# A change to a kernel

A Trainium2 kernel in Tile for eight cores. Each change is traced through the code before it is run; then its result is given, and at the end why.

## The inputs

From the reference program:

~~~python
kernel_name = 'mk_vit_tower_d1_tok_img2048_r4_af148f'
~~~

The reference program's inputs, by name, type and shape, before any split over the cores:

~~~text
x: bfloat16 [8, 256, 64, 2]
L0_tok_log_dt: bfloat16 [256]
L0_tok_log_w_real: bfloat16 [256, 64]
L0_tok_w_imag: bfloat16 [256, 64]
L0_attn_w_q: bfloat16 [512, 2048]
L0_attn_w_k: bfloat16 [512, 512]
L0_attn_w_v: bfloat16 [512, 512]
L0_attn_w_o: bfloat16 [2048, 512]
L0_ffn_select_weight: bfloat16 [8, 512, 8]
L0_ffn_select_mean_diff: bfloat16 [8, 512]
L0_ffn_imp_center: bfloat16 [8]
L0_ffn_imp_slope: bfloat16 [8]
L0_ffn_lora_update: bfloat16 [8, 512, 8]
L0_ffn_lora_degen: bfloat16 [8, 512, 8]
L0_ffn_bias_w: bfloat16 [8, 512]
L0_ffn_debias_w: bfloat16 [8, 512]
~~~

## The kernel

This version passes the check below.

~~~python
import numpy as np
import ml_dtypes
import concourse.bass as bass
import concourse.tile as tile
from concourse import mybir
from concourse.libnrt import PhysicalAddress, get_dma_mask_from_physical, logical_to_physical_core_id
BF = mybir.dt.bfloat16
F32 = mybir.dt.float32
ACT = mybir.ActivationFunctionType
ALU = mybir.AluOpType
AX = mybir.AxisListType
ET = mybir.EngineType
MAGIC = 12582912.0
TWO_PI = 6.283185
def input_shard_spec():
    ax = ("core_a", "core_b", "hbm")
    return {
        "x": (None, ax, None, None),
        "L0_tok_log_dt": (ax,),
        "L0_tok_log_w_real": (ax, None),
        "L0_tok_w_imag": (ax, None),
    }
def bc(ap, axis, n):
    ap = ap.unsqueeze(axis)
    shape = list(ap.shape)
    shape[axis] = n
    return ap.broadcast_to(shape)
def host_consts():
    p = np.arange(128)
    ident = np.eye(128, dtype=np.float32)
    mask = np.where(p[None, :] > p[:, None], np.float32(-1e30), np.float32(0.0))
    mask = np.concatenate([np.zeros((128, 128), np.float32), mask], axis=1)
    ones = np.ones((128, 128), np.float32)
    d = p % 64
    inv = 1.0 / 10000.0 ** (np.arange(0, 128, 2, dtype=np.float64) / 128)
    ang = np.arange(256)[None, :] * inv[d][:, None]
    cos, sin = np.cos(ang), np.sin(ang)
    sgn = np.where(p < 64, 1.0, -1.0)[:, None]
    sc = 1.0 / np.sqrt(128.0)
    sin_s = sin * sgn
    blob = np.concatenate([ident, ones, mask, cos * sc, sin_s * sc, cos, sin], axis=1)
    r = p % 2
    ph = np.zeros((128, 6), np.float64)
    ph[:, 0] = np.where(r == 0, 0.25, 0.0)
    ph[:, 1] = np.where(r == 0, 0.5, 0.25)
    ph[:, 2] = 0.25
    ph[:, 3] = 0.0
    ph[:, 4] = np.where(r == 0, 0.25, 0.5)
    ph[:, 5] = np.where(r == 0, 0.5, -0.25)
    lvec = np.concatenate([np.arange(16) * 8.0, np.arange(8), np.arange(4) * 128.0])
    f = np.zeros((128, 64), np.float64)
    f[:, 0:28] = lvec[None, :]
    f[:, 28:34] = ph
    f[:, 34:40] = ph * TWO_PI
    f[:, 40] = 1e-5
    f[:, 41] = np.float64(TWO_PI) * 0.25
    f[:, 42:50] = 2.0 ** (100 - 28 * np.arange(8))[None, :]
    perm = np.zeros((128, 128), np.float32)
    perm[p ^ 1, p] = np.where(r == 0, -1.0, 1.0)
    blob = np.concatenate([ident, perm, blob[:, 128:]], axis=1)
    return blob.astype(ml_dtypes.bfloat16), f.astype(np.float32)
def kernel(tc, ins, outs):
    nc = tc.nc
    out = outs[0]
    V, S, G, T, SY = nc.vector, nc.scalar, nc.gpsimd, nc.tensor, nc.sync
    x, log_dt, lwr, wim = ins["x"], ins["L0_tok_log_dt"], ins["L0_tok_log_w_real"], ins["L0_tok_w_imag"]
    wq, wk, wv, wo = (ins["L0_attn_w_" + c] for c in "qkvo")
    fsel, fmean, fcen, fslo, fupd, fdeg, fbias, fdeb = (
        ins["L0_ffn_" + n] for n in ("select_weight", "select_mean_diff", "imp_center", "imp_slope",
                                     "lora_update", "lora_degen", "bias_w", "debias_w"))
    cb_np, cf_np = host_consts()
    cb_d = nc.inline_tensor(cb_np)
    cf_d = nc.inline_tensor(cf_np)
    groups = [list(range(8))]
    with (
        tc.sbuf_pool(name="w", bufs=1) as wp,
        tc.sbuf_pool(name="wk", bufs=2) as kp,
        tc.sbuf_pool(name="xs", bufs=8) as xp_,
        tc.sbuf_pool(name="pk", bufs=3) as pk,
        tc.sbuf_pool(name="nsp", bufs=3) as nsp,
        tc.psum_pool(name="sc", bufs=4) as psc,
        tc.psum_pool(name="pt", bufs=1) as ppt,
        tc.psum_pool(name="po", bufs=1) as ppo,
        tc.psum_pool(name="acc", bufs=2) as pac,
    ):
        S.preload_act_table_set("natural_log_exp_and_others")
        ldt = wp.tile([32, 1], BF, name="ldt")
        wrw = wp.tile([32, 64], BF, name="wrw")
        wiw = wp.tile([32, 64], BF, name="wiw")
        xt = wp.tile([128, 2, 128], BF, name="xt")
        cf = wp.tile([128, 64], F32, name="cf")
        cb0 = wp.tile([128, 384], BF, name="cb0")
        cb = wp.tile([128, 1280], BF, name="cb")
        SY.dma_start(out=ldt[:], in_=log_dt[:].unsqueeze(1))
        SY.dma_start(out=wrw[:], in_=lwr[:, :])
        SY.dma_start(out=wiw[:], in_=wim[:, :])
        SY.dma_start(out=cf[:], in_=cf_d[:, :])
        SY.dma_start(out=xt[:], in_=x[:, :, :, :].flatten().rearrange("(t p f) -> p t f", t=2, p=128))
        SY.dma_start(out=cb0[:], in_=cb_d[:, 0:384])
        ident, perm, ones = (cb0[:, 128 * i:128 * i + 128] for i in range(3))
        maskb = cb[:, 0:256]
        cosk, sink, cosq, sinq = (cb[:, 256 + 256 * i:512 + 256 * i] for i in range(4))
        eps = cf[:, 40:41]
        wk_s = wp.tile([128, 4, 512], BF, name="wk_s")
        wv_s = wp.tile([128, 4, 512], BF, name="wv_s")
        wq_s = wp.tile([128, 4, 2048], BF, name="wq_s")
        wo_s = wp.tile([128, 16, 512], BF, name="wo_s")
        SY.dma_start(out=wk_s[:], in_=wk.rearrange("(b p) d -> p b d", p=128))
        SY.dma_start(out=cb[:], in_=cb_d[:, 384:1664])
        SY.dma_start(out=wv_s[:], in_=wv.rearrange("(b p) d -> p b d", p=128))
        for i in range(4):
            SY.dma_start(out=wq_s[:, i, :], in_=wq[128 * i:128 * i + 128, :])
        wf = wp.tile([128, 4, 144], BF, name="wf")
        dg = wp.tile([128, 4, 8, 9], BF, name="dg")
        md = wp.tile([24, 512], BF, name="md")
        rhs72 = wp.tile([72, 512], BF, name="rhs72")
        cs = wp.tile([1, 16], BF, name="cs")
        G.memset(wf[:, :, 72:144], 0.0)
        wfs = wf[:, :, 0:64].rearrange("p b (n s) -> p b n s", n=8)
        wfu = wf[:, :, 72:144].rearrange("p b (n s) -> p b n s", n=8)
        SY.dma_start(out=md[0:8, :], in_=fmean[:, :])
        SY.dma_start(out=md[8:16, :], in_=fdeb[:, :])
        SY.dma_start(out=md[16:24, :], in_=fbias[:, :])
        SY.dma_start(out=cs[:, 0:8], in_=fcen[:].unsqueeze(0))
        SY.dma_start(out=cs[:, 8:16], in_=fslo[:].unsqueeze(0))
        with nc.allow_non_contiguous_dma("ffn weights"):
            for b in range(4):
                sl = slice(128 * b, 128 * b + 128)
                SY.dma_start(out=wfs[:, b], in_=fsel[:, sl, :].rearrange("n p s -> p n s"))
                SY.dma_start(out=wfu[:, b, :, 0:8], in_=fupd[:, sl, :].rearrange("n p s -> p n s"))
        mt = wp.tile([128, 4, 24], BF, name="mt")
        pr = wp.tile([128, 4, 144], BF, name="pr")
        csb = wp.tile([128, 24], F32, name="csb")
        kc = wp.tile([128, 144], F32, name="kc")
        wm = wp.tile([128, 144], F32, name="wm")
        wc = wp.tile([128, 4, 144], BF, name="wc")
        order = tc.manual_schedule(engines={ET.PE, ET.DVE, ET.Activation, ET.Pool})
        order.__enter__()
        w1cm = tc.sbuf_pool(name="w1", bufs=1)
        w1 = w1cm.__enter__()
        identf = w1.tile([32, 32], F32, name="identf")
        G.memset(identf[:], 0.0)
        G.affine_select(out=identf[:], in_=identf[:], pattern=[[-1, 32]], compare_op=ALU.not_equal, fill=1.0,
                        base=0, channel_multiplier=1)
        dt_ = w1.tile([32, 1], F32, name="dt_")
        en = w1.tile([32, 64], F32, name="en")
        S.activation(out=dt_[:], in_=ldt[:], func=ACT.Exp)
        S.activation(out=en[:], in_=wrw[:], func=ACT.Exp)
        nat = w1.tile([32, 4, 64, 2], F32, name="nat")
        w2 = w1.tile([32, 64], F32, name="w2")
        w3 = w1.tile([32, 64], F32, name="w3")
        V.tensor_scalar(nat[:, 1], bc(en[:], 2, 2), dt_[:], -1.0, ALU.mult, ALU.mult)
        V.tensor_scalar(nat[:, 0], bc(wiw[:], 2, 2), dt_[:], 1.0 / (2.0 * np.pi), ALU.mult, ALU.mult)
        G.tensor_tensor(w2[:], en[:], en[:], ALU.mult)
        G.tensor_tensor(w3[:], wiw[:], wiw[:], ALU.mult)
        G.tensor_tensor(w2[:], w2[:], w3[:], ALU.add)
        tps = [(psc, "s")] * 4
        tq = w1.tile([128, 4, 32], F32, name="tq")
        def nat_t(i, eng):
            pool_, tag_ = tps[i]
            tp = pool_.tile([128, 32], F32, name=f"tp{i}", tag=tag_)
            T.transpose(tp[:], nat[:, i].rearrange("h n r -> h (n r)"), identf[:])
            if eng is S:
                S.copy(tq[:, i, :], tp[:])
            else:
                eng.tensor_copy(tq[:, i, :], tp[:])
        nat_t(1, V)
        nat_t(0, V)
        lvec = cf[:, 0:28]
        tt = w1.tile([128, 28, 32], F32, name="tt")
        ee = w1.tile([128, 28, 32], BF, name="ee")
        aa = w1.tile([128, 28, 32], F32, name="aa")
        er_t = w1.tile([128, 32], F32, name="er_t")
        er = er_t[:]
        kk = w1.tile([128, 2, 28, 32], F32, name="kk")
        dd = w1.tile([128, 2, 28, 32], F32, name="dd")
        ss = w1.tile([128, 2, 28, 32], BF, name="ss")
        tab = w1.tile([128, 2, 28, 32], BF, name="tab")
        rng = [(0, 16), (0, 16), (16, 24), (16, 24), (24, 28), (24, 28)]
        def scaled(dst, i, lo, hi, eng):
            eng.tensor_tensor(dst[:, lo:hi, :], bc(tq[:, i, :], 1, hi - lo), bc(lvec[:, lo:hi], 2, 32), ALU.mult)
        def trig(*gs):
            for g in gs:
                lo, hi = rng[g]
                V.tensor_scalar(kk[:, g % 2, lo:hi, :], tt[:, lo:hi, :], cf[:, 28 + g:29 + g], MAGIC, ALU.add, ALU.add)
            for g in gs:
                lo, hi = rng[g]
                V.scalar_tensor_tensor(dd[:, g % 2, lo:hi, :], kk[:, g % 2, lo:hi, :], MAGIC, tt[:, lo:hi, :],
                                       ALU.subtract, ALU.subtract)
        def sin(g):
            lo, hi = rng[g]
            return S.activation(out=ss[:, g % 2, lo:hi, :], in_=dd[:, g % 2, lo:hi, :], func=ACT.Sin,
                                scale=-TWO_PI, bias=cf[:, 34 + g:35 + g])
        scaled(tt, 0, 0, 16, V)
        scaled(aa, 1, 16, 28, G)
        scaled(aa, 1, 0, 16, V)
        scaled(tt, 0, 16, 28, G)
        S.activation(out=er, in_=tq[:, 1, :], func=ACT.Exp)
        S.activation(out=w3[:], in_=w2[:], func=ACT.Ln)
        S.activation(out=w2[:], in_=w3[:], func=ACT.Exp, scale=-1.0)
        S.activation(out=ee[:, 16:28, :], in_=aa[:, 16:28, :], func=ACT.Exp)
        S.activation(out=ee[:, 0:16, :], in_=aa[:, 0:16, :], func=ACT.Exp)
        G.tensor_tensor(nat[:, 2], bc(en[:], 2, 2), bc(w2[:], 2, 2), ALU.mult)
        G.tensor_tensor(nat[:, 3], bc(wiw[:], 2, 2), bc(w2[:], 2, 2), ALU.mult)
        trig(0)
        trig(2, 3)
        trig(4, 5)
        sin(0)
        sin(2)
        z1 = w1.tile([128, 6, 32], F32, name="z1")
        S.activation(out=z1[:, 0, :], in_=dd[:, 0, 17, :], func=ACT.Sin, scale=-TWO_PI, bias=cf[:, 36:37])
        sin(3)
        S.activation(out=z1[:, 1, :], in_=dd[:, 1, 17, :], func=ACT.Sin, scale=-TWO_PI)
        nat_t(2, S)
        nat_t(3, S)
        xps = [ppt.tile([128, 256], BF, name="xps0", tag="pt"), psc.tile([128, 256], BF, name="xps1", tag="s")]
        xdup = w1.tile([128, 2, 2, 64, 2], BF, name="xdup")
        xd = w1.tile([128, 2, 256], BF, name="xd")
        xv = xt[:].rearrange("p t (n r) -> p t n r", r=2)
        for comp in range(2):
            G.tensor_copy(xdup[:, comp], bc(xv[:, :, :, comp], 3, 2))
            for ti in range(2):
                T.transpose(xps[comp][:, 128 * ti:128 * ti + 128],
                            xdup[:, comp, ti].rearrange("p n r -> p (n r)"), ident)
        V.tensor_tensor(tab[:, 0, 0:16, :], ss[:, 0, 0:16, :], ee[:, 0:16, :], ALU.mult)
        xvp = ppo.tile([128, 16, 32], F32, name="xvp", tag="po")
        T.matmul(xvp[:], perm, tab[:, 0, 0:16, :], start=True, stop=True)
        V.tensor_tensor(tab[:, :, 16:24, :], ss[:, :, 16:24, :], bc(ee[:, 16:24, :], 1, 2), ALU.mult)
        sin(4)
        sin(5)
        S.copy(tab[:, 1, 0:16, :], xvp[:])
        for comp in range(2):
            S.copy(xd[:, comp, :], xps[comp][:])
        S.preload_act_table_set("natural_log_exp_and_others")
        NQ = 4
        HQ = 32 // NQ
        zab = [[w1.tile([128, 16, 8, HQ], BF, name=f"z{v}{hh}") for hh in range(NQ)] for v in range(2)]
        def zprod(v, hh):
            hs = slice(HQ * hh, HQ * hh + HQ)
            (G if (v, hh) in ((0, 3), (1, 3), (1, 2)) else V).tensor_tensor(zab[v][hh][:], bc(tab[:, v, 0:16, hs], 2, 8), bc(tab[:, v, 16:24, hs], 1, 16), ALU.mult)
        zprod(0, NQ - 1)
        zprod(1, NQ - 1)
        zprod(1, 2)
        V.tensor_tensor(z1[:, 3, :], z1[:, 0, :], er, ALU.mult)
        V.scalar_tensor_tensor(z1[:, 4, :], z1[:, 1, :], 2.0, er, ALU.mult, ALU.mult)
        V.tensor_scalar(z1[:, 3, :], z1[:, 3, :], -1.0, 2.0, ALU.add, ALU.mult)
        zprod(0, 0)
        fr = w1.tile([128, 4, 32], F32, name="fr")
        V.tensor_tensor(fr[:, 0:2, :], bc(z1[:, 3, :], 1, 2), tq[:, 2:4, :], ALU.mult)
        V.tensor_tensor(fr[:, 2:4, :], bc(z1[:, 4, :], 1, 2), tq[:, 2:4, :], ALU.mult)
        V.tensor_tensor(tab[:, :, 24:28, :], ss[:, :, 24:28, :], bc(ee[:, 24:28, :], 1, 2), ALU.mult)
        fq = w1.tile([128, 2, 32], BF, name="fq")
        V.tensor_tensor(fq[:, 0, :], fr[:, 3, :], fr[:, 0, :], ALU.subtract)
        V.scalar_tensor_tensor(fq[:, 1, :], fr[:, 2, :], -1.0, fr[:, 1, :], ALU.mult, ALU.subtract)
        zprod(1, 0)
        g1 = w1.tile([128, 2, 4, 32], BF, name="g1")
        g2 = w1.tile([128, 2, 4, 32], BF, name="g2")
        gg = w1.tile([128, 2, 4, 32], BF, name="gg")
        V.tensor_tensor(g1[:], tab[:, :, 24:28, :], bc(bc(fq[:, 0, :], 1, 4), 1, 2), ALU.mult)
        V.tensor_tensor(g2[:], tab[:, :, 24:28, :], bc(bc(fq[:, 1, :], 1, 4), 1, 2), ALU.mult)
        V.tensor_tensor(gg[:, 0], g1[:, 0], g2[:, 1], ALU.add)
        V.tensor_tensor(gg[:, 1], g1[:, 1], g2[:, 0], ALU.subtract)
        r1 = w1.tile([128, 8, 4, 32], BF, name="r1")
        r2 = w1.tile([128, 8, 4, 32], BF, name="r2")
        xdv = xd[:].rearrange("p k (c h) -> p k c h", c=8)
        send = wp.tile([128, 8, 4, 32], BF, name="send")
        wps = pac.tile([128, 384], F32, name="wps", tag="acc")
        def rprod(hs):
            V.tensor_tensor(r1[:, :, :, hs], bc(xdv[:, 0, :, hs], 2, 4), bc(gg[:, 0, :, hs], 1, 8), ALU.mult)
            V.tensor_tensor(r2[:, :, :, hs], bc(xdv[:, 1, :, hs], 2, 4), bc(gg[:, 1, :, hs], 1, 8), ALU.mult)
            V.tensor_tensor(r1[:, :, :, hs], r1[:, :, :, hs], r2[:, :, :, hs], ALU.add)
        rprod(slice(0, 16))
        zprod(0, 1)
        zprod(1, 1)
        rprod(slice(16, 32))
        zprod(0, 2)
        for hh in (0, 1, 3, 2):
            pool_, tag_ = tps[hh]
            ps = pool_.tile([128, HQ, 32], F32, name=f"s1_{hh}", tag=tag_)
            for h in range(HQ):
                rhs = r1[:, :, :, HQ * hh + h].rearrange("p c b -> p (c b)")
                for v in range(2):
                    T.matmul(ps[:, h, :], zab[v][hh][:, :, :, h].rearrange("p i j -> p (i j)"), rhs,
                             start=(v == 0), stop=(v == 1))
            if hh == 2:
                mps = ppt.tile([128, 4, 24], BF, name="mps", tag="pt")
                for b in range(4):
                    T.transpose(mps[:, b, :], md[:, 128 * b:128 * b + 128], ident[0:24, 0:24])
                V.tensor_scalar(mt[:], mps[:], -1.0, None, ALU.mult)
                for _ in range(5):
                    T.matmul(wps[:], ident, cb0[:], start=True, stop=True)
            S.copy(send[:, :, :, HQ * hh:HQ * hh + HQ], ps[:].rearrange("p h (c b) -> p c b h", c=8))
        order.__exit__(None, None, None)
        w1cm.__exit__(None, None, None)
        xr = wp.tile([128, 8, 128], BF, name="xr")
        with tc.collective(replica_groups=groups, shared_outs=[xr[:]], sems=1) as cc:
            (recv,) = cc.sems
            inc = cc.remote_dma_broadcast_einops(xr[:], send[:].rearrange("p c b h -> p c (b h)"),
                                                 remote_sem=recv, rearrange="R p S f -> S p R f")
            cc.wait_inc(recv, inc, acquire=[xr[:]])
        xrv = xr[:].rearrange("p r (b h) -> p r b h", b=4)
        xrb = xr[:].rearrange("p r (b h) -> p b r h", b=4)
        xm = wp.tile([128, 4, 256], BF, name="xm")
        sq = wp.tile([128, 4, 256], BF, name="sq")
        xc = wp.tile([128, 4, 256], BF, name="xc")
        s1 = psc.tile([128, 256], F32, name="ln_s1", tag="s")
        for b in range(4):
            T.matmul(s1[:], ones, xrv[:, :, b, :], start=(b == 0), stop=(b == 3))
        first = None
        for b in range(4):
            i_ = V.scalar_tensor_tensor(xm[:, b, :].rearrange("p (r h) -> p r h", r=8),
                                        s1[:].rearrange("p (r h) -> p r h", r=8), -1.0 / 512, xrb[:, b],
                                        ALU.mult, ALU.add)
            first = first or i_
            S.activation(out=sq[:, b, :], in_=xm[:, b, :], func=ACT.Square)
        G.tensor_copy(xc[:].rearrange("p b (r h) -> p b r h", r=8), xrb)
        def after_a2a(ins_):
            tc.add_manual_dep(ins_.ins, first.ins.name, mybir.DependencyInfo(
                mybir.DependencyClass.Sync, mybir.DependencyReason.DATA), reason="load behind the exchange")
        for i in range(4):
            after_a2a(SY.dma_start(out=wo_s[:, 4 * i:4 * i + 4, :],
                                   in_=wo[512 * i:512 * i + 512, :].rearrange("(b p) d -> p b d", p=128)))
            with nc.allow_non_contiguous_dma("ffn weights"):
                after_a2a(SY.dma_start(out=dg[:, i, :, 0:8],
                                       in_=fdeg[:, 128 * i:128 * i + 128, :].rearrange("n p s -> p n s")))
        prs = pr[:, :, 0:64].rearrange("p b (n s) -> p b n s", n=8)
        pru = pr[:, :, 72:144].rearrange("p b (n s) -> p b n s", n=8)
        G.tensor_scalar(wf[:, :, 64:72], mt[:, :, 0:8], 2.0, None, ALU.mult)
        for b in range(4):
            G.tensor_tensor(prs[:, b], wfs[:, b], bc(mt[:, b, 0:8], 2, 8), ALU.mult)
            G.tensor_tensor(pru[:, b], wfu[:, b], bc(mt[:, b, 8:16], 2, 9), ALU.mult)
        G.tensor_tensor(pr[:, :, 64:72], mt[:, :, 0:8], mt[:, :, 0:8], ALU.mult)
        lpcm = tc.sbuf_pool(name="late", bufs=1)
        lp = lpcm.__enter__()
        kT = lp.tile([128, 4, 256], BF, name="kT")
        kR = lp.tile([128, 4, 128], BF, name="kR")
        qA = [lp.tile([128, 2, 128], BF, name=f"qA{i}") for i in range(8)]
        qC = [lp.tile([128, 2, 128], BF, name=f"qC{i}") for i in range(8)]
        qB = [lp.tile([128, 2, 128], BF, name=f"qB{i}") for i in range(8)]
        v_s = [lp.tile([128, 512], BF, name=f"v{i}") for i in range(2)]
        def proj_mm(w, col0):
            ps = psc.tile([128, 2, 256], F32, name="pj", tag="s")
            for j in range(2):
                for b in range(4):
                    T.matmul(ps[:, j, :], w[:, b, col0 + 128 * j:col0 + 128 * j + 128], xm[:, b, :],
                             start=(b == 0), stop=(b == 3))
            xs = xp_.tile([128, 2, 256], BF, name="rp_x")
            S.copy(xs[:], ps[:])
            return xs
        order = tc.manual_schedule(engines={ET.PE, ET.DVE, ET.Activation, ET.Pool})
        order.__enter__()
        wps = psc.tile([128, 384], F32, name="wps2", tag="s")
        for _ in range(2):
            T.matmul(wps[:], ident, cb0[:], start=True, stop=True)
        kps0 = psc.tile([128, 2, 256], F32, name="pj", tag="s")
        s2 = psc.tile([128, 256], F32, name="ln_s2", tag="s")
        s2t = ppo.tile([128, 18], F32, name="ln_s2t", tag="po")
        T.matmul(s2t[:, 2:18], ones[0:1, :], cs[:], start=True, stop=True)
        for b in range(4):
            T.matmul(kps0[:, 0, :], wk_s[:, b, 0:128], xm[:, b, :], start=(b == 0), stop=(b == 3))
        for b in range(4):
            T.matmul(s2[:], ones, sq[:, b, :], start=(b == 0), stop=(b == 3))
        for b in range(4):
            T.matmul(kps0[:, 1, :], wk_s[:, b, 128:256], xm[:, b, :], start=(b == 0), stop=(b == 3))
        for i in range(2):
            for b in range(4):
                T.matmul(s2t[:, i:i + 1], sq[:, b, 128 * i:128 * i + 128], ones[:, 0:1], start=(b == 0), stop=(b == 3))
        rs = wp.tile([128, 256], BF, name="rs")
        lnv1 = wp.tile([128, 258], F32, name="lnv1")
        rt = wp.tile([128, 2], F32, name="rt")
        S.activation(out=lnv1[:, 0:256], in_=s2[:], func=ACT.Ln, bias=eps, scale=1.0 / 512)
        S.activation(out=rs[:], in_=lnv1[:, 0:256], func=ACT.Exp, scale=-0.5)
        tbl = wp.tile([128, 4, 256], BF, name="tbl")
        V.tensor_tensor(tbl[:, 0:2], cb[:, 256:768].rearrange("p (k t) -> p k t", k=2), bc(rs[:], 1, 2), ALU.mult)
        xk = [xp_.tile([128, 2, 256], BF, name="rp_x")]
        S.copy(xk[0][:], kps0[:])
        S.activation(out=lnv1[:, 256:258], in_=s2t[:, 0:2], func=ACT.Ln, bias=eps, scale=1.0 / 512)
        S.activation(out=rt[:], in_=lnv1[:, 256:258], func=ACT.Exp, scale=-0.5)
        S.copy(csb[:, 0:16], s2t[:, 2:18])
        G.tensor_tensor(csb[:, 16:24], csb[:, 0:8], csb[:, 8:16], ALU.mult)
        G.tensor_scalar(csb[:, 8:16], csb[:, 8:16], -1.0, None, ALU.mult)
        xq = {}
        def q_mm(g, i):
            ps = psc.tile([128, 2, 256], F32, name="pj", tag="s")
            for j in range(2):
                c0 = 512 * g + 256 * i + 128 * j
                for b in range(4):
                    T.matmul(ps[:, j, :], wq_s[:, b, c0:c0 + 128], xm[:, b, :], start=(b == 0), stop=(b == 3))
            return ps
        def q_evac(g, i, ps):
            xs = xp_.tile([128, 2, 256], BF, name="rp_x")
            S.copy(xs[:], ps[:])
            xq.setdefault(g, []).append(xs)
        def q_half(g, i):
            q_evac(g, i, q_mm(g, i))
        def q_rope(g, i):
            V.tensor_tensor(qA[2 * g + i][:], xq[g][i][:, :, 0:128], bc(tbl[:, 2, 0:128], 1, 2), ALU.mult)
            V.tensor_tensor(qB[2 * g + i][:], xq[g][i][:, :, 0:128], bc(tbl[:, 3, 0:128], 1, 2), ALU.mult)
        tb3 = wp.tile([128, 128], BF, name="tb3")
        def sign_table():
            S.copy(tb3[0:64], tbl[0:64, 3, 128:256])
            S.activation(out=tb3[64:128], in_=tbl[64:128, 3, 128:256], func=ACT.Copy, scale=-1.0)
        tbq = [lp.tile([128, 2, 128], BF, name=f"tbq{i}") for i in range(8)]
        def q1_tb(g, i):
            xs, tb = xq[g][i], tbq[2 * g + i]
            G.tensor_tensor(tb[0:64], xs[64:128, :, 128:256], bc(tb3[64:128], 1, 2), ALU.mult)
            G.tensor_tensor(tb[64:128], xs[0:64, :, 128:256], bc(tb3[0:64], 1, 2), ALU.mult)
        def q1_mul(g, i, eng):
            eng.tensor_tensor(qC[2 * g + i][:], xq[g][i][:, :, 128:256], bc(tbl[:, 2, 128:256], 1, 2), ALU.mult)
        def q1_add(g, i, eng):
            eng.tensor_tensor(qC[2 * g + i][:], qC[2 * g + i][:], tbq[2 * g + i][:], ALU.add)
        def k_rope(g0, n, eng):
            xs, ks = xk[g0 // 2][:, g0 % 2:g0 % 2 + n], slice(g0, g0 + n)
            ta = kp.tile([128, n, 256], BF, name=f"rp_a{n}")
            tb = kp.tile([128, n, 256], BF, name=f"rp_b{n}")
            eng.tensor_tensor(tb[0:64], xs[64:128], bc(tbl[64:128, 1], 1, n), ALU.mult)
            eng.tensor_tensor(tb[64:128], xs[0:64], bc(tbl[0:64, 1], 1, n), ALU.mult)
            eng.tensor_tensor(ta[:], xs, bc(tbl[:, 0], 1, n), ALU.mult)
            V.tensor_tensor(kT[:, ks, :], ta[:], tb[:], ALU.add)
            V.tensor_copy(kR[0:64, ks, :], kT[64:128, ks, 0:128])
            V.tensor_scalar(kR[64:128, ks, :], kT[0:64, ks, 0:128], -1.0, None, ALU.mult)
        def v_proj():
            for i in range(2):
                ps = psc.tile([128, 512], F32, name="pv", tag="s")
                for b in range(4):
                    T.matmul(ps[:], xm[:, b, 128 * i:128 * i + 128], wv_s[:, b, :], start=(b == 0), stop=(b == 3))
                S.activation(out=v_s[i][:], in_=ps[:], func=ACT.Copy, scale=rt[:, i:i + 1])
        oT = lp.tile([128, 16, 256], BF, name="oT")
        fin = []
        class Ffn:
            def __init__(self, t_, h2):
                self.t, self.h2 = t_, h2
                self.ln = kp.tile([128, 8], F32, name="ln")
                self.mv = kp.tile([128, 2], F32, name="mv")
                self.sm = kp.tile([128, 8, 8], F32, name="sm")
                self.gm = kp.tile([128, 6], F32, name="gm")
                self.fs = kp.tile([128, 144], F32, name="fs")
                self.rstd = self.ln[:, 1:2]
            def hb_copy(self):
                self.hb = kp.tile([128, 512], BF, name="hb")
                (S.copy if self.t else V.tensor_copy)(self.hb[:], self.h2[:])
            def stats(self):
                self.st = kp.tile([128, 6], F32, name="st")
                V.bn_stats(self.st[:], self.h2[:])
            def xpose(self):
                self.xp = [psc.tile([128, 256], BF, name="xp0", tag="s"), psc.tile([128, 256], BF, name="xp1", tag="s")]
                for b in range(4):
                    T.transpose(self.xp[b // 2][:, 128 * (b % 2):128 * (b % 2) + 128],
                                self.hb[:, 128 * b:128 * b + 128], ident)
            def ht_copy(self):
                self.hT = kp.tile([128, 512], BF, name="hT")
                S.copy(self.hT[:, 0:256], self.xp[0][:])
                V.tensor_copy(self.hT[:, 256:512], self.xp[1][:])
            def aggr(self):
                V.bn_aggr(self.mv[:], self.st[:])
                S.activation(out=self.ln[:, 0:1], in_=self.mv[:, 1:2], func=ACT.Ln, bias=eps)
                S.activation(out=self.rstd, in_=self.ln[:, 0:1], func=ACT.Exp, scale=-0.5)
            def proj(self):
                self.fp = psc.tile([128, 144], F32, name="fp", tag="s")
                for b in range(4):
                    T.matmul(self.fp[:], self.hT[:, 128 * b:128 * b + 128], wc[:, b, :], start=(b == 0), stop=(b == 3))
            def norms(self):
                ln, rstd = self.ln, self.rstd
                V.scalar_tensor_tensor(ln[:, 2:3], self.mv[:, 1:2], 512.0, rstd, ALU.mult, ALU.mult)
                G.tensor_scalar(ln[:, 4:5], rstd, 1.0, None, ALU.add)
                G.tensor_scalar(ln[:, 5:6], rstd, -1.0, None, ALU.mult)
                G.tensor_tensor(ln[:, 6:7], self.mv[:, 0:1], rstd, ALU.mult)
                G.tensor_tensor(ln[:, 3:4], self.mv[:, 0:1], ln[:, 5:6], ALU.mult)
            def fs_a(self):
                V.scalar_tensor_tensor(self.fs[:, 0:72], self.fp[:, 0:72], self.rstd, kc[:, 0:72], ALU.mult, ALU.add)
                V.tensor_tensor(self.ln[:, 2:3], self.ln[:, 2:3], self.rstd, ALU.mult)
            def gate1(self):
                sm = self.sm
                self.a2 = kp.tile([128, 8, 8], F32, name="a2")
                fsv = self.fs[:, 0:64].rearrange("p (n s) -> p n s", n=8)
                V.tensor_tensor(self.a2[:], fsv, fsv, ALU.mult)
                V.tensor_scalar(sm[:, 1, :], self.fs[:, 64:72], self.ln[:, 2:3], None, ALU.add)
                V.reciprocal(sm[:, 1, :], sm[:, 1, :])
                V.tensor_reduce(sm[:, 0, :], self.a2[:], AX.X, ALU.add)
                V.tensor_tensor(sm[:, 1, :], sm[:, 1, :], csb[:, 8:16], ALU.mult)
            def gate2(self):
                sm = self.sm
                V.tensor_tensor(sm[:, 0, :], sm[:, 0, :], sm[:, 1, :], ALU.mult)
                V.tensor_tensor(sm[:, 0, :], sm[:, 0, :], csb[:, 16:24], ALU.add)
                S.activation(out=sm[:, 2, :], in_=sm[:, 0, :], func=ACT.Exp)
            def fs_b(self):
                V.scalar_tensor_tensor(self.fs[:, 72:144], self.fp[:, 72:144], self.rstd, kc[:, 72:144],
                                       ALU.mult, ALU.add)
            def pick(self):
                sm, gm = self.sm, self.gm
                V.tensor_scalar(sm[:, 2, :], sm[:, 2, :], 1.0, 1e38, ALU.add, ALU.min, accum_out=gm[:, 0:1])
                V.scalar_tensor_tensor(sm[:, 3, :], sm[:, 2, :], gm[:, 0:1], cf[:, 42:50], ALU.is_le, ALU.mult,
                                       accum_out=gm[:, 1:2])
                V.reciprocal(gm[:, 2:3], gm[:, 0:1])
            def masked(self):
                self.mk = kp.tile([128, 8, 9], BF, name="mk")
                V.scalar_tensor_tensor(self.mk[:], bc(self.sm[:, 3, :], 2, 9), self.gm[:, 1:2],
                                       self.fs[:, 72:144].rearrange("p (n s) -> p n s", n=8), ALU.is_ge, ALU.mult)
            def coefs(self):
                gm, ln = self.gm, self.ln
                V.tensor_scalar(gm[:, 4:5], gm[:, 2:3], ln[:, 5:6], ln[:, 4:5], ALU.mult, ALU.add)
                V.tensor_scalar(gm[:, 5:6], gm[:, 2:3], ln[:, 6:7], ln[:, 3:4], ALU.mult, ALU.add)
            def skip(self):
                gm = self.gm
                self.hx = kp.tile([128, 512], F32, name="hx")
                for c in range(self.t + 1):
                    w_ = slice(256 * c, 256 * c + 512 // (self.t + 1))
                    S.activation(out=self.hx[:, w_], in_=self.h2[:, w_], func=ACT.Identity, scale=gm[:, 4:5],
                                 bias=gm[:, 5:6])
            def mk_t(self):
                self.mkp = psc.tile([72, 128], BF, name="mkp", tag="s")
                T.transpose(self.mkp[:], self.mk[:].rearrange("p n s -> p (n s)"), ident)
            def expert(self):
                mkT = kp.tile([72, 128], BF, name="mkT")
                V.tensor_copy(mkT[:], self.mkp[:])
                self.yp = []
                for c in range(self.t + 1):
                    w_ = slice(256 * c, 256 * c + 512 // (self.t + 1))
                    yp = psc.tile([128, 512 // (self.t + 1)], F32, name="yp", tag="s")
                    T.matmul(yp[:], mkT[:], rhs72[:, w_], start=True, stop=True)
                    self.yp.append(yp)
            def final(self):
                fo = kp.tile([128, 512], BF, name="fo")
                fin.append(fo)
                for c in range(self.t + 1):
                    w_ = slice(256 * c, 256 * c + 512 // (self.t + 1))
                    V.scalar_tensor_tensor(fo[:, w_], self.yp[c][:], self.gm[:, 2:3], self.hx[:, w_], ALU.mult, ALU.add)
        allf = [lp.tile([128, 8, 512], BF, name=f"allf{t_}") for t_ in range(2)]
        cccm = tc.collective(replica_groups=groups, shared_outs=[allf[0][:], allf[1][:]], sems=3)
        def gather(t_, cc):
            tok = slice(128 * t_, 128 * t_ + 128)
            for arm in tc.SwitchCoreId([ET.Pool, ET.SP], n=128):
                rank = arm.logical % 8
                root = arm.logical - rank
                phys = logical_to_physical_core_id(root, arm.node_id_4)
                pa = PhysicalAddress.from_phys(phys, node_id=arm.node_id_4)
                masks = {}
                for r in range(1, 8):
                    src = logical_to_physical_core_id(root + r, arm.node_id_4)
                    masks[r] = get_dma_mask_from_physical(src, phys)
                pieces = [(0, 256, cc.sems[1]), (256, 512, cc.sems[2])] if t_ else [(0, 512, cc.sems[0])]
                if rank:
                    for lo, hi, sem in pieces:
                        cc.remote_dma(allf[t_][:, rank, lo:hi], fin[t_][:, lo:hi], remote_sem=sem,
                                      pid=pa.pnc, routing_id=pa.rid, dma_engine_mask=masks[rank])
                else:
                    if t_ == 0:
                        cc.wait_entry_barrier(synchronizes=[allf[0][:], allf[1][:]])
                    tot = sum(bin(m).count("1") for m in masks.values())
                    SY.dma_start(out=out[0, tok, :], in_=fin[t_][:])
                    for lo, hi, sem in pieces:
                        cc.wait_inc(sem, tot, acquire=[allf[t_][:, 1:8, lo:hi]])
                        SY.dma_start(out=out[1:8, tok, lo:hi].rearrange("c p l -> p c l"),
                                     in_=allf[t_][:, 1:8, lo:hi])
        items = [(t_, g) for t_ in range(2) for g in range(4)]
        prob, trans, acc = {}, {}, {}
        sc = {}
        def sc_mm(i):
            t_, g = items[i]
            nk, hps = 128 * (t_ + 1), 4 // (t_ + 1)
            nm = kp.tile([128, 4], F32, name="nm")
            rsum = kp.tile([128, 4], F32, name="rsum")
            pe = pk.tile([128, 4, nk], BF, name=f"pe{t_}")
            banks = []
            for jj in range(4 // hps):
                sA = psc.tile([128, hps, nk], F32, name="sA", tag="s")
                for j2 in range(hps):
                    j = jj * hps + j2
                    T.matmul(sA[:, j2, :], (qC if t_ else qA)[2 * g + j // 2][:, j % 2, :], kT[:, g, 0:nk],
                             start=True, stop=(t_ == 1))
                    if t_ == 0:
                        T.matmul(sA[:, j2, :], qB[2 * g + j // 2][:, j % 2, :], kR[:, g, 0:nk], start=False, stop=True)
                banks.append([sA, None])
            sc[i] = nm, banks
            prob[i] = pe, rsum
        def te(i, *js):
            t_, g = items[i]
            nk, hps = 128 * (t_ + 1), 4 // (t_ + 1)
            nm, banks = sc[i]
            pe, rsum = prob[i]
            for j in js:
                bank, j2 = banks[j // hps], j % hps
                if bank[1] is None:
                    bank[1] = nsp.tile([128, hps, nk], F32, name="ns", tag="ns")
                sA, ns = bank
                V.tensor_tensor_reduce(ns[:, j2, :], sA[:, j2, :], maskb[:, 256 - nk:256], -1.0, 3.0e38,
                                       ALU.add, ALU.min, nm[:, j:j + 1])
                S.activation(out=pe[:, j, :], in_=ns[:, j2, :], func=ACT.Exp, scale=-1.0,
                             bias=nm[:, j:j + 1], accum_out=rsum[:, j:j + 1])
        def normalise(i):
            pe, rsum = prob[i]
            rinv = kp.tile([128, 4], F32, name="rinv")
            V.reciprocal(rinv[:], rsum[:])
            for j in range(4):
                V.tensor_scalar(pe[:, j, :], pe[:, j, :], rinv[:, j:j + 1], None, ALU.mult)
        def transposes(i):
            t_, g = items[i]
            pe, _ = prob[i]
            pts = pk.tile([128, 4, t_ + 1, 128], BF, name=f"pts{t_}")
            if i < 6:
                SY.dma_start_transpose(out=pts[:].rearrange("p j b q -> p (j b) q"),
                                       in_=pe[:].rearrange("p j k -> p (j k)"))
            else:
                pp = [ppt.tile([128, 4, 128], BF, name="pp0", tag="pt"),
                      psc.tile([128, 4, 128], BF, name="pp1", tag="s")]
                for half in range(2):
                    for jj in range(4):
                        j, blk = 2 * half + jj // 2, jj % 2
                        T.transpose(pp[half][:, jj, :], pe[:, j, 128 * blk:128 * blk + 128], ident)
                pps[i] = pp
            trans[i] = pts
        pps = {}
        def t_evac(i):
            V.tensor_copy(trans[i][:, 0:2].rearrange("p j b q -> p (j b) q"), pps[i][0][:])
            S.copy(trans[i][:, 2:4].rearrange("p j b q -> p (j b) q"), pps[i][1][:])
        def pv(i):
            t_, g = items[i]
            vs, ts = slice(128 * g, 128 * g + 128), slice(128 * t_, 128 * t_ + 128)
            if i == 7:
                for hf in range(2):
                    o0 = (psc if hf else ppo).tile([128, 2, 128], F32, name=f"oh{hf}", tag="s" if hf else "po")
                    for blk in range(2):
                        T.matmul(o0[:], v_s[blk][:, vs], trans[i][:, 2 * hf:2 * hf + 2, blk], start=(blk == 0), stop=(blk == 1))
                    (S.copy if hf else V.tensor_copy)(oT[:, 4 * g + 2 * hf:4 * g + 2 * hf + 2, ts], o0[:])
                return
            o0 = ppo.tile([128, 4, 128], F32, name="o0", tag="po")
            for blk in range(t_ + 1):
                T.matmul(o0[:], v_s[blk][:, vs], trans[i][:, :, blk], start=(blk == 0), stop=(blk == t_))
            S.copy(oT[:, 4 * g:4 * g + 4, ts], o0[:])
        def out_proj(i):
            t_, g = items[i]
            ts = slice(128 * t_, 128 * t_ + 128)
            if g == 0:
                acc[t_] = pac.tile([128, 512], F32, name="h2", tag="acc")
            h2 = acc[t_]
            for h in range(4 * g, 4 * g + 4):
                T.matmul(h2[:], oT[:, h, ts], wo_s[:, h, :], start=(h == 0), stop=(h == 15), skip_group_check=True)
            if g == 0:
                for b in range(4):
                    T.matmul(h2[:, 128 * b:128 * b + 128], xc[:, b, ts], ident,
                             start=False, stop=False, skip_group_check=True)
        q_half(0, 0)
        q_half(0, 1)
        k_rope(0, 1, V)
        V.tensor_tensor(tbl[:, 2:4], cb[:, 768:1280].rearrange("p (k t) -> p k t", k=2), bc(rs[:], 1, 2), ALU.mult)
        q_rope(0, 0)
        q_rope(0, 1)
        sign_table()
        q_half(1, 0)
        q_half(1, 1)
        for i in range(2):
            q1_tb(0, i)
            q1_mul(0, i, G)
            q1_add(0, i, G)
        sc_mm(0)
        k_rope(1, 1, V)
        pk1 = [psc.tile([128, 2, 256], F32, name="pj", tag="s")]
        for j in range(2):
            for b in range(4):
                T.matmul(pk1[0][:, j, :], wk_s[:, b, 256 + 128 * j:384 + 128 * j], xm[:, b, :],
                         start=(b == 0), stop=(b == 3))
        te(0, 0, 1)
        xk.append(xp_.tile([128, 2, 256], BF, name="rp_x"))
        S.copy(xk[1][:], pk1[0][:])
        te(0, 2, 3)
        q_rope(1, 0)
        q_rope(1, 1)
        q_half(2, 0)
        sc_mm(1)
        k_rope(2, 1, V)
        p21 = q_mm(2, 1)
        te(1, 0, 1)
        q_evac(2, 1, p21)
        normalise(0)
        transposes(0)
        te(1, 2, 3)
        q_rope(2, 0)
        q_rope(2, 1)
        for i in range(2):
            q1_tb(1, i)
            q1_mul(1, i, G)
        p30 = q_mm(3, 0)
        kps = ppt.tile([128, 2, 144], F32, name="kps", tag="pt")
        for k_, w_ in enumerate((pr, wf)):
            for b in range(4):
                T.matmul(kps[:, k_], ones, w_[:, b, :], start=(b == 0), stop=(b == 3))
        sc_mm(2)
        q_evac(3, 0, p30)
        k_rope(3, 1, V)
        p31 = q_mm(3, 1)
        te(2, 0, 1)
        q_evac(3, 1, p31)
        normalise(1)
        transposes(1)
        te(2, 2, 3)
        G.tensor_scalar(dg[:, :, :, 8], mt[:, :, 16:24], -1.0, None, ALU.mult)
        for i in range(2):
            q1_tb(2, i)
            q1_mul(2, i, G)
        q_rope(3, 0)
        q_rope(3, 1)
        v_proj()
        sc_mm(3)
        for i in range(2):
            q1_add(1, i, V)
        te(3, 0, 1)
        pv(0)
        sc_mm(4)
        normalise(2)
        transposes(2)
        te(3, 2, 3)
        for i in range(2):
            q1_tb(3, i)
        for i in range(3, 7):
            te(i + 1, 0, 1, 2)
            pv(i - 2)
            out_proj(i - 3)
            normalise(i)
            transposes(i)
            te(i + 1, 3)
            if i == 3:
                for k_ in range(2):
                    q1_add(2, k_, V)
                    q1_mul(3, k_, V)
            if i == 4:
                for k_ in range(2):
                    q1_add(3, k_, V)
            if i + 2 < 8:
                sc_mm(i + 2)
            if i == 5:
                V.tensor_copy(kc[:], kps[:, 0])
                V.tensor_scalar(wm[:], kps[:, 1], 1.0 / 512, None, ALU.mult)
                G.tensor_tensor(wc[:], wf[:], bc(wm[:], 1, 4), ALU.subtract)
                G.memset(kc[:, 72:144].rearrange("p (n s) -> p n s", n=8)[:, :, 8], 1.0)
        f0 = Ffn(0, acc[0])
        t_evac(6)
        f0.hb_copy()
        pv(5)
        out_proj(4)
        normalise(7)
        transposes(7)
        f0.xpose()
        t_evac(7)
        f0.stats()
        pv(6)
        f0.ht_copy()
        f0.aggr()
        out_proj(5)
        dps = ppt.tile([72, 512], BF, name="dps", tag="pt")
        for b in range(4):
            T.transpose(dps[:, 128 * b:128 * b + 128], dg[:, b].rearrange("p n s -> p (n s)"), ident)
        f0.proj()
        f0.norms()
        pv(7)
        f0.fs_a()
        f0.gate1()
        f0.gate2()
        f0.fs_b()
        V.tensor_copy(rhs72[:], dps[:])
        out_proj(6)
        f0.pick()
        f0.masked()
        f0.mk_t()
        f0.coefs()
        f0.skip()
        out_proj(7)
        f0.expert()
        f1 = Ffn(1, acc[1])
        f0.final()
        f1.hb_copy()
        f1.stats()
        f1.xpose()
        f1.ht_copy()
        f1.aggr()
        f1.proj()
        f1.norms()
        f1.fs_a()
        f1.gate1()
        f1.gate2()
        f1.fs_b()
        f1.pick()
        f1.masked()
        f1.mk_t()
        f1.coefs()
        f1.skip()
        f1.expert()
        f1.final()
        order.__exit__(None, None, None)
        cc = cccm.__enter__()
        gather(0, cc)
        gather(1, cc)
        cccm.__exit__(None, None, None)
        lpcm.__exit__(None, None, None)
~~~

## The check

Each version is built for the chip and then run in the instruction-level simulator with its race detector on. The run must end, and the outputs must be finite and agree with the reference within bounds. A version can fail by a data race, a semaphore race, a deadlock, NaN or inf, wrong values, a read of memory that it has not written, or a refusal by the build. The simulator fills memory that was never written with NaN and refuses most reads of bytes that still belong to an earlier tile. Tile gives a tile its slot at its first write; tiles of one tag take their slots in the order in which the code first writes them, while other ready work may be reordered; a deadlock over slots is found when the kernel is built.

## Change 1, to the kernel above

~~~diff
--- before.py
+++ after.py
@@ -630,12 +630,13 @@
         def out_proj(i):
             t_, g = items[i]
             ts = slice(128 * t_, 128 * t_ + 128)
-            if g == 0:
-                acc[t_] = pac.tile([128, 512], F32, name="h2", tag="acc")
+            if i == 0:
+                acc[0] = pac.tile([128, 512], F32, name="h2", tag="acc")
             h2 = acc[t_]
             for h in range(4 * g, 4 * g + 4):
-                T.matmul(h2[:], oT[:, h, ts], wo_s[:, h, :], start=(h == 0), stop=(h == 15), skip_group_check=True)
-            if g == 0:
+                T.matmul(h2[:], oT[:, h, ts], wo_s[:, h, :], start=(i == 0 and h == 0), stop=(h == 15),
+                         skip_group_check=True)
+            if i == 0:
                 for b in range(4):
                     T.matmul(h2[:, 128 * b:128 * b + 128], xc[:, b, ts], ident,
                              start=False, stop=False, skip_group_check=True)
@@ -697,6 +698,7 @@
         for i in range(2):
             q1_tb(2, i)
             q1_mul(2, i, G)
+            q1_add(2, i, G)
         q_rope(3, 0)
         q_rope(3, 1)
         v_proj()
@@ -711,6 +713,8 @@
         te(3, 2, 3)
         for i in range(2):
             q1_tb(3, i)
+            q1_mul(3, i, G)
+            q1_add(3, i, G)
         for i in range(3, 7):
             te(i + 1, 0, 1, 2)
             pv(i - 2)
@@ -718,56 +722,54 @@
             normalise(i)
             transposes(i)
             te(i + 1, 3)
-            if i == 3:
-                for k_ in range(2):
-                    q1_add(2, k_, V)
-                    q1_mul(3, k_, V)
-            if i == 4:
-                for k_ in range(2):
-                    q1_add(3, k_, V)
             if i + 2 < 8:
                 sc_mm(i + 2)
-            if i == 5:
-                V.tensor_copy(kc[:], kps[:, 0])
-                V.tensor_scalar(wm[:], kps[:, 1], 1.0 / 512, None, ALU.mult)
-                G.tensor_tensor(wc[:], wf[:], bc(wm[:], 1, 4), ALU.subtract)
-                G.memset(kc[:, 72:144].rearrange("p (n s) -> p n s", n=8)[:, :, 8], 1.0)
+            if i == 4:
+                acc[1] = pac.tile([128, 512], F32, name="h2", tag="acc")
+                T.matmul(acc[1][:], maskb[:, 0:128], cb[:, 0:512], start=True, stop=False, skip_group_check=True)
+                for b in range(4):
+                    T.matmul(acc[1][:, 128 * b:128 * b + 128], xc[:, b, 128:256], ident,
+                             start=False, stop=False, skip_group_check=True)
         f0 = Ffn(0, acc[0])
         t_evac(6)
         f0.hb_copy()
         pv(5)
         out_proj(4)
         normalise(7)
+        V.tensor_copy(kc[:], kps[:, 0])
+        V.tensor_scalar(wm[:], kps[:, 1], 1.0 / 512, None, ALU.mult)
+        G.tensor_tensor(wc[:], wf[:], bc(wm[:], 1, 4), ALU.subtract)
+        G.memset(kc[:, 72:144].rearrange("p (n s) -> p n s", n=8)[:, :, 8], 1.0)
         transposes(7)
+        t_evac(7)
+        pv(6)
         f0.xpose()
-        t_evac(7)
         f0.stats()
-        pv(6)
         f0.ht_copy()
         f0.aggr()
-        out_proj(5)
         dps = ppt.tile([72, 512], BF, name="dps", tag="pt")
         for b in range(4):
             T.transpose(dps[:, 128 * b:128 * b + 128], dg[:, b].rearrange("p n s -> p (n s)"), ident)
+        pv(7)
+        V.tensor_copy(rhs72[:], dps[:])
         f0.proj()
         f0.norms()
-        pv(7)
+        out_proj(5)
         f0.fs_a()
         f0.gate1()
         f0.gate2()
         f0.fs_b()
-        V.tensor_copy(rhs72[:], dps[:])
         out_proj(6)
         f0.pick()
         f0.masked()
-        f0.mk_t()
         f0.coefs()
         f0.skip()
         out_proj(7)
+        f0.mk_t()
         f0.expert()
         f1 = Ffn(1, acc[1])
+        f1.hb_copy()
         f0.final()
-        f1.hb_copy()
         f1.stats()
         f1.xpose()
         f1.ht_copy()
~~~

### Trace

1. The hunks in order.
- `out_proj`: `acc[0]` is allocated only at `i == 0`. `start` becomes `(i == 0 and h == 0)`, and the `xc` identity matmuls run only for `i == 0`.
- After `q1_mul(2, i, G)`: `q1_add(2, i, G)` is added.
- After `q1_tb(3, i)`: `q1_mul` and `q1_add` for g=3 move to Pool. They touch `qC[4..7]`, `tbq[4..7]` and the `rp_x` tiles.
- Loop `range(3, 7)`: the V versions of those adds leave. The `kc`/`wm`/`wc` block at `i == 5`, which reads PSUM tile `kps`, leaves. A seed of `acc[1]` enters at `i == 4`, using `maskb[:, 0:128]`, `cb[:, 0:512]`, and tag "acc" of `pac`.
- After the loop: the `kc`/`wm`/`wc` block lands after `normalise(7)`. `t_evac(7)`, `pv(6)`, `pv(7)`, `out_proj(5)`, the `rhs72` copy, `f0.mk_t` and `f1.hb_copy` change places, touching tags "s", "pt" and "po".

2. Seed of `acc[1]`. Is `maskb[:, 0:128]` really zero? The final blob is ident (0:128), perm (128:256), ones (256:384), mask (384:640). `cb` is loaded from columns 384:1664, so `cb[:, 0:256]` is the mask, whose first 128 columns are `np.zeros((128, 128))`. The moving operand `cb[:, 0:512]` holds -1e30 in part of columns 128:256, which is finite in bf16, so each product is a signed zero. The result is a [128, 512] fp32 block of zeros, exactly one 2 KiB bank, issued with `start=True`. The four `xc` matmuls then add with `start=False`. For i=4, `start=(i == 0 and h == 0)` is False, so `out_proj(4)` accumulates and does not wipe the seed. The Trainium skill's PSUM page says a matmul without `first_mm` adds where the bit is set, and the seed sets it over the whole bank. Values hold.

3. Slots of "acc", bufs=2. First writes come in the order `wps`, `acc[0]` (`out_proj(0)` at trip i=3), `acc[1]` (trip i=4). The third tile needs the slot of `wps`, whose last access is the warm-up matmuls in the first manual section. Trips i=3..6 run `out_proj(0..3)` into `acc[0]`, and `acc[1]` is a different bank, so the open groups do not share a zero region. No trouble comes from here.

4. The rope moves. Does every score matmul still find its `qC`? `sc_mm(6)` at trip i=4 reads `qC[4]` and `qC[5]`, now completed by `q1_add(2, i, G)` well before. `sc_mm(7)` at trip i=5 reads `qC[6]` and `qC[7]`, completed before the loop. All operands are SBUF bf16 tiles, legal for Pool. `rp_x` order is xk0, q00, q01, q10, q11, xk1, q20, q21, q30, q31 with 8 buffers; the ninth needs one freed slot and the tenth a second, and xk0 (last read by `k_rope(1, 1, V)`) and q00 (last read by `q1_mul(0, 0, G)`) can give them. Both readers precede the evacuations that need the slots.

5. The moved `kps` readers. `kps = ppt.tile([128, 2, 144], F32, name="kps", tag="pt")` sits in a pool opened with `bufs=1`. Its readers are `V.tensor_copy(kc[:], kps[:, 0])` and `V.tensor_scalar(wm[:], kps[:, 1], ...)`. Who is the next tile of tag "pt"? `transposes(i)` has `if i < 6` for the DMA path; at i=6 it takes `ppt.tile([128, 4, 128], BF, name="pp0", tag="pt")`.

6. The trips by hand for "pt". At i=3, 4 and 5 `transposes` uses `dma_start_transpose` and touches no "pt" tile. Previously the `kps` readers ran at the end of trip 5, so the slot was free when trip 6 called `transposes(6)`. Now trip 5 no longer contains them, and trip 6 issues `T.transpose(pp[half][:, jj, :], ...)` with half=0 as the first write of `pp0`. That write needs the single slot, which is released only after every accessor of `kps`, the two V reads included.

7. Where do those V reads stand? Vector order after trip 6 is: `t_evac(6)`, whose `V.tensor_copy(trans[i][:, 0:2]..., pps[i][0][:])` reads `pp0`; then `f0.hb_copy()`; then `normalise(7)`; then the `kc` copy and the `wm` op. So `t_evac(6)` on Vector waits for `transposes(6)`, `transposes(6)` on PE waits for the slot of `kps`, and that slot waits for the `kc` and `wm` ops behind `t_evac(6)` on Vector.

8. Could reordering break the cycle by lifting the `kc` copy? Its input `kps` is ready long before. But this code is inside `tc.manual_schedule(engines={ET.PE, ET.DVE, ET.Activation, ET.Pool})`, closed only at the later `order.__exit__`. DVE and PE are both listed, so the written order on each is taken as fixed. The Trainium skill describes the Vector queue as strict FIFO, so nothing at run time lifts it either. PE has no other way round: `hb_copy` is also tied, since `acc[0]` is closed by `out_proj(3)`, but the cycle needs only the "pt" slot.

9. The remaining places. `t_evac(7)` now precedes `f0.xpose()`, which frees its "s" tile earlier. `dps` in "pt" follows `pp0` of i=7, whose V reader is `t_evac(7)` above it. `rhs72` is copied before `f0.expert`. `f0.mk_t` after `out_proj(7)` only delays PE. `f1.hb_copy` on Scalar reads `acc[1]` after `out_proj(7)`. `wc` and `kc` are written before `f0.proj` and `f0.fs_a`. None of these adds a second fault.

10. Weighing. The seed, the rope moves and the tail moves hold. The single "pt" slot gives a closed circle, `kps` release → `kc`/`wm` on Vector → `t_evac(6)` → `transposes(6)` → `kps` release, certain if the written engine order is kept. It should surface while slots are assigned at build, as a deadlock, before any value is computed. The residual doubt is whether the manual schedule could still lift the `kc` copy.

Verdict before the run: it deadlocks (chance of passing: 4 in 100).

### Result

The version deadlocked.

~~~text
concourse.bass_interp.DeadlockException: Deadlock detected!
Tile pp0_978 (needed by I-980, InstMatmult from kernel.py::609) is waiting for a slot of tag 'pt' of pool 'pt' (bufs=1); all of that tag's slots are held by kps_707.
If the tiles on a line above must be live at the same time, raise bufs= for their tag or give some of them another tag.
Core 0, ins I-981, InstMatmult from kernel.py::609 deadlocked waiting for instruction I-980, InstMatmult from kernel.py::609 to start in instruction I-981
Core 0, ins I-982, InstMatmult from kernel.py::609 deadlocked waiting for instruction I-981, InstMatmult from kernel.py::609 to start in instruction I-982
Core 0, ins I-986, InstMatmult from kernel.py::609 deadlocked waiting for instruction I-985, InstMatmult from kernels/tile_own_f
~~~

## Trying a fix

Steps 5 to 8 found it: `pp0_978`, first written by I-980 in `transposes(6)`, waits for `kps_707` in the one slot of tag 'pt' (bufs=1). The two Vector readers of `kps` must precede `t_evac(6)`; the block can stay after the loop. The message is cut.

~~~diff
--- before.py
+++ after.py
@@ -732,4 +732,8 @@
                              start=False, stop=False, skip_group_check=True)
         f0 = Ffn(0, acc[0])
+        V.tensor_copy(kc[:], kps[:, 0])
+        V.tensor_scalar(wm[:], kps[:, 1], 1.0 / 512, None, ALU.mult)
+        G.tensor_tensor(wc[:], wf[:], bc(wm[:], 1, 4), ALU.subtract)
+        G.memset(kc[:, 72:144].rearrange("p (n s) -> p n s", n=8)[:, :, 8], 1.0)
         t_evac(6)
         f0.hb_copy()
@@ -737,8 +741,4 @@
         out_proj(4)
         normalise(7)
-        V.tensor_copy(kc[:], kps[:, 0])
-        V.tensor_scalar(wm[:], kps[:, 1], 1.0 / 512, None, ALU.mult)
-        G.tensor_tensor(wc[:], wf[:], bc(wm[:], 1, 4), ALU.subtract)
-        G.memset(kc[:, 72:144].rearrange("p (n s) -> p n s", n=8)[:, :, 8], 1.0)
         transposes(7)
         t_evac(7)
~~~

Before the block, Vector has only `te(7, 3)` left, and its score bank comes from `sc_mm(7)` in trip 5. Both `kps` reads can therefore finish while PE waits at `transposes(6)`; the slot then passes to `pp0` and `t_evac(6)` follows. No tile is added. The remaining risk is a fault in the seed of `acc[1]` or the reordered tail that the build never reached; the slots of tags "s", "pt" and "po" there retrace without a circle. Chance of passing: 91 in 100.

The patched version passed the check.

The pass confirms the circle over the "pt" slot and that the rest of the change gets through the check; the version was not run on a chip. The patch cures the fault: both `kps` reads now come ahead of `t_evac(6)`, with no added wait or tile. It gives up only the block's place behind `normalise(7)`, so four operations stand earlier. The end of trip 5, where the original kernel has them, is another place to mend.

## Why change 1 failed

A slot is released only after every accessor of its tile. With `bufs=1`, under a manual schedule, no instruction that needs the next tile of the tag, directly or through other waits, may stand, in the written order of an engine that it lists, ahead of a reader of the old one. The slot rule is Tile's; `tc.manual_schedule` fixes the order on PE and DVE. In the original kernel the two Vector reads of `kps` at `i == 5` stood before `transposes(6)` and `t_evac(6)` and so protected these lines.

On a chip. The build stops while the instructions are being ordered, so no program exists and nothing reaches a chip.

The trace in hindsight. The forecast was right, and steps 5 to 8 decided it. Recounted, ten `rp_x` tiles in 8 slots, three "acc" tiles in 2, and the zero block in `cb[:, 0:128]` all stand.

Step 10 left a doubt whether the manual schedule could lift the `kc` copy; the deadlock shows that it did not, as step 8 had argued. The trace named no second fault, and the patched version showed none: it keeps the seed, the rope moves and the other tail moves, and together they passed the check.

To carry over. When readers of a tile in a `bufs=1` tag are moved later under a manual schedule, find the next tile of that tag and check that no reader of the old tile now stands, in its engine's order, behind an instruction that needs the new one, directly or through other waits.
